# A change to a kernel

A Trainium2 kernel in raw Bass. Each change is traced through the code before it is run; then its result is given, and at the end why.

## The inputs

From the reference program:

~~~python
kernel_name = 'mk_early_fusion_d1_tok_img768_r4_7822e2'
~~~

The reference program's inputs, by name, type and shape:

~~~text
x: float32 [32, 3, 224, 224]
txt: float32 [32, 128, 192]
L0_tok_W_lin: float32 [192, 768]
L0_tok_b_lin: float32 [192]
L0_tok_cls_token: float32 [1, 192]
L0_attn_qkv_w: float32 [3, 192, 192]
L0_attn_c_proj_w: float32 [192, 192]
L0_ffn_shared_gate: float32 [192, 384]
L0_ffn_shared_up: float32 [192, 384]
L0_ffn_shared_down: float32 [384, 192]
L0_ffn_routed_gate: float32 [3, 192, 384]
L0_ffn_routed_up: float32 [3, 192, 384]
L0_ffn_routed_down: float32 [3, 384, 192]
L0_ffn_router_w: float32 [192, 3]
L0_ffn_routing_bias: float32 [3]
~~~

## The kernel

This version passes the check below. Parts that the changes do not touch are left out, as marked.

~~~python
from contextlib import ExitStack
import concourse.bass as bass
from concourse import mybir
F32 = mybir.dt.float32
F32R = mybir.dt.float32r
I32 = mybir.dt.int32
ALU = mybir.AluOpType
ACT = mybir.ActivationFunctionType
AX_X = mybir.AxisListType.X
BATCH, CHANNELS, IMAGE = 32, 3, 224
GRID = 14
PATCH = IMAGE // GRID
PATCH_DIM = CHANNELS * PATCH * PATCH
PATCHES = GRID * GRID
TXT, DIM = 128, 192
HEADS, HEAD_DIM = 12, 16
EXPERTS, INNER = 3, 384
FFNS = EXPERTS + 1
TOKENS = 1 + PATCHES + TXT
LN_EPS, RMS_EPS, ATTN_SCALE = 1e-5, 1.1920928955078125e-07, 0.12
RSQRT_MAGIC = 0x5F3759DF
RSQRT_STEPS = 11
P = 128
H = 64
KT = PATCH_DIM // P
TILES = 3
# ... lines 27 to 31 left out
COLS = 2 * P + COLS2
COLS1 = COLS - P
TILE_AT = [0, P, 2 * P]
TILE_COLS = [P, P, COLS2]
QK = 2 * DIM
REST = DIM - P
WIDE = DIM + REST
BLOCKS = DIM // H
PAIRS = HEADS // 2
GROUP = 4
GROUPS = HEADS // GROUP
SLOT = 32
HALF_V = DIM // 2
QV = DIM + HALF_V
P_LAST = COLS
P_MID = COLS + COLS2
P_COLS = P_MID + COLS1
W_QKV, W_PROJ = 0, 3 * DIM
W_ROWS = 4 * DIM
R_COLS = EXPERTS + EXPERTS % 2
CHUNKS = INNER // P
UNITS = FFNS * CHUNKS
SUMS = 2 * FFNS
# ... lines 55 to 60 stand in the diff
class Signal:
    def __init__(self, sem, per_batch):
        self.sem, self.per_batch = sem, per_batch
    def at(self, batch, count):
        return self.per_batch * batch + count
def later(batch):
    return not (isinstance(batch, int) and batch == 0)
def build(nc, xp, txt, w_tok, bias, cls, w_a, w_b, w_ffn, w_route, w_down, b_router, rot_cos, rot_sin,
          mask, identity, out):
    with ExitStack() as ctx:
        def sb(name, shape, dt=F32):
            return ctx.enter_context(nc.sbuf_tensor(name, shape, dt))
        def signal(name, per_batch):
            return Signal(ctx.enter_context(nc.semaphore(name)), per_batch)
# ... lines 75 to 78 left out
        bias_rows = sb("bias_rows", [P, 2, DIM])
        router_bias = sb("router_bias", [R_COLS, 1])
        cos_t = sb("cos_t", [P, 2 * TILES, HEAD_DIM])
        sin_t = sb("sin_t", [P, 2 * TILES, HEAD_DIM // 2])
        causal = sb("causal", [P, P])
        power = sb("power", [P, 3, TILES])
        w_tok_s = sb("w_tok_s", [P, KT, DIM])
# ... lines 86 to 88 left out
        wf = sb("wf", [P, UNITS, BLOCKS, 2, P], F32R)
        wr = sb("wr", [P, BLOCKS, R_COLS], F32R)
        w_down_s = sb("w_down_s", [P, UNITS, DIM])
        x_s = sb("x_s", [P, KT, SEEN])
        h0 = sb("h0", [P, TILES, DIM])
# ... lines 94 to 96 left out
        rows = sb("rows", [P, TILES, BLOCKS, 2, H])
        xt = sb("xt", [P, 4, COLS], F32R)
        rms = sb("rms", [P, 4, TILES * 2 * HEADS])
        rotated = sb("rotated", [P, TILES * 2 * HEADS, HEAD_DIM])
        crossed = sb("crossed", [P, TILES * 2 * HEADS, HEAD_DIM // 2])
        q_split = sb("q_split", [P, TILES * HEADS, 4, HEAD_DIM], F32R)
        k_split = sb("k_split", [P, TILES * HEADS, 4, HEAD_DIM], F32R)
        v_ones = sb("v_ones", [P, 2, TILES, HEADS // 2, SLOT])
        residual = sb("residual", [P, TILES, DIM])
        qt = sb("qt", [P, PAIRS, COLS], F32R)
        kt = sb("kt", [P, PAIRS, COLS], F32R)
        probs = sb("probs", [P, HEADS, P_COLS])
        y_cols = sb("y_cols", [P, GROUPS, COLS])
        row_sum = sb("row_sum", [P, TILES, HEADS])
        h1 = sb("h1", [P, TILES, DIM])
        stats2 = sb("stats2", [P, TILES, 6])
        mean_var2 = sb("mean_var2", [P, TILES, 2])
        rstd2 = sb("rstd2", [P, 4, TILES])
        xt2 = sb("xt2", [P, BLOCKS, 2, COLS], F32R)
        route_e = sb("route_e", [P, COLS])
        route = sb("route", [P, 8, TILES, EXPERTS])
        tanh_g = sb("tanh_g", [P, 2, COLS])
        gated = sb("gated", [P, 2, COLS])
        ht = sb("ht", [P, UNITS, COLS])
        o = sb("o", [P, TILES, DIM])
        squares = sb("squares", [P, TILES * QK])
        wide = rows[:].rearrange("p t b a d -> p t (b a d)")[:, :, 0:WIDE]
        ps = ctx.enter_context(nc.psum_tensor("ps", [P, 8, 512], F32))
        GATE, UP = (2, 4, 6), (3, 5, 7)
# ... lines 126 to 140 left out
        n1_turned = signal("n1_turned", 2)
        qkv_done = signal("qkv_done", TILES)
        qk_turned = signal("qk_turned", 2 * PAIRS)
        score_done = signal("score_done", 2 * PAIRS)
        value_done = signal("value_done", GROUPS)
        y_turned = signal("y_turned", 1)
        yt_turned = signal("yt_turned", 2)
        proj_done = signal("proj_done", 2)
        n2_turned = signal("n2_turned", BLOCKS)
        unit_done = signal("unit_done", UNITS)
        down_done = signal("down_done", SUMS)
        router_done = signal("router_done", 1)
# ... lines 153 to 159 stand in the diff
        lo_copied = signal("lo_copied", 2)
        qt_kept = signal("qt_kept", PAIRS)
        exp_done = signal("exp_done", 2 * PAIRS)
        y_kept = signal("y_kept", GROUPS)
        yt_hi = signal("yt_hi", 2)
        n2_applied = signal("n2_applied", 1)
        xt2_hi = signal("xt2_hi", BLOCKS)
        route_exp = signal("route_exp", 1)
        tanh_done = signal("tanh_done", UNITS)
        h0_ready = signal("h0_ready", 2)
        n1_moments = signal("n1_moments", 1)
# ... lines 171 to 182 stand in the diff
        h1_ready = signal("h1_ready", 1)
        n2_moments = signal("n2_moments", 1)
        n2_root = signal("n2_root", 3)
        n2_ready = signal("n2_ready", 1)
        xt2_lo = signal("xt2_lo", BLOCKS)
        route_seen = signal("route_seen", 1)
        gate_used = signal("gate_used", UNITS)
# ... lines 190 to 196 stand in the diff
        def shaped(view, dims, offset=0):
            return bass.AP(view.tensor, view.offset + offset, [list(view.ap[0]), *dims])
        def accumulator(e, t):
            return ps[0:TILE_COLS[t], (6 if e == 1 else 4) + t // 2, (t % 2) * DIM:(t % 2 + 1) * DIM]
        def qkv_part(t, at, width):
            return ps[:, QKV_BANK[t]:QKV_BANK[t] + 2, at:at + width]
        raw = probs[:].rearrange("p a b -> p (a b)")
        raw_a, raw_b = raw[:, 0:W_ROWS], raw[:, W_ROWS:2 * W_ROWS]
        raw_r = raw[:, 2 * W_ROWS:2 * W_ROWS + BLOCKS * R_COLS].rearrange("p (b c) -> p b c", c=R_COLS)
        in_ht = shaped(ht[:], [[BLOCKS * P, SPLIT_AT[3]], [P, BLOCKS], [1, P]])
        raw_f = [in_ht[:, SPLIT_AT[j]:SPLIT_AT[j + 1]] for j in range(3)]
        raw_f += [shaped(spare[:], [[BLOCKS * P, 1], [P, BLOCKS], [1, P]]) for spare in (tanh_g, gated)]
        block = ctx.enter_context(nc.Block())
        def turns(engine, turn, last=BATCH - 2):
# ... lines 211 to 219 left out
        def _(sp):
            sp.dma_start(w_tok_s[:], w_tok).then_inc(s_tok, 16)
            sp.dma_start(x_s[:], xp[0]).then_inc(x_loaded.sem, 16)
            sp.dma_start(bias_rows[1:P, 0, :], bias.partition_broadcast(P - 1)).then_inc(s_const, 16)
            sp.dma_start(bias_rows[0:SEEN1, 1, :], bias.partition_broadcast(SEEN1)).then_inc(s_const, 16)
# ... lines 225 to 229 left out
            sp.dma_start(cos_t[:], rot_cos).then_inc(s_const, 16)
            sp.dma_start(sin_t[:], rot_sin).then_inc(s_const, 16)
            sp.dma_start(causal[:], mask).then_inc(s_const, 16)
            sp.dma_start(router_bias[:], b_router).then_inc(s_const, 16)
# ... lines 234 to 239 left out
            def turn(i, E, L, A, F):
                b0, b1, b2, b3 = i + 2, i + 1, i, i - 1
                if L:
                    if A:
                        sp.wait_ge(h1_ready.sem, h1_ready.at(b2, 1))
# ... lines 245 to 247 left out
                if E:
                    sp.wait_ge(n1_applied.sem, n1_applied.at(b1, 1))
# ... lines 250 to 255 left out
                if F:
                    sp.wait_ge(summed.sem, summed.at(b3, SUMS))
                    sp.dma_start(out[b3, 0:2 * P, :].rearrange("(t p) d -> p t d", p=P), o[:, 0:2, :]).then_inc(stored.sem, 16)
                    sp.dma_start(out[b3, 2 * P:TOKENS, :], o[0:REAL2, 2, :]).then_inc(stored.sem, 16)
# ... lines 260 to 265 left out
        def _(pe):
            def mm(dst, lhs, rhs, first, last):
                return nc.tensor.matmul(dst, lhs, rhs, start=first, stop=last)
            def turned(dst, src, n):
                return nc.tensor.transpose(dst, src, ident[0:n, 0:n])
            def tile_cols(t):
                return slice(TILE_AT[t], TILE_AT[t] + TILE_COLS[t])
            def split_by_rows(dst, act_t, cols, w0, w1):
                w = slice(w0, w1)
                dst = dst[0:cols.stop - cols.start]
                mm(dst, act_t[:, 0, cols], wa_hi[:, w], True, False)
                mm(dst, act_t[:, 0, cols], wa_lo[:, w], False, False)
                mm(dst, act_t[:, 1, cols], wa_hi[:, w], False, False)
                mm(dst, act_t[:, 2, cols], wb[:, w], False, False)
                return mm(dst, act_t[:, 3, cols], wb[:, w], False, True)
            def turn_wide(half, bank, done):
                for t in range(TILES):
                    n = TILE_COLS[t]
                    last = turned(ps[:, bank + half, tile_cols(t)], wide[0:n, t, half * P:half * P + P], n)
                last.then_inc(done.sem, 1)
            def embed(b):
                pe.wait_ge(x_loaded.sem, x_loaded.at(b, 16))
                for t, n in enumerate((P, SEEN1)):
                    for j in range(KT):
                        last = mm(ps[0:n, EMBED_BANK, t * DIM:(t + 1) * DIM], x_s[:, j, t * P:t * P + n],
                                  w_tok_s[:, j, :], j == 0, j == KT - 1)
                last.then_inc(embedded.sem, 1)
            def unit(k, b, L, A):
                if k == 0:
                    pe.wait_ge(xt2_hi.sem, xt2_hi.at(b, BLOCKS))
                    pe.wait_ge(xt2_lo.sem, xt2_lo.at(b, BLOCKS))
                    pe.wait_ge(route_seen.sem, route_seen.at(b, 1))
                    if L:
                        pe.wait_ge(h0_ready.sem, h0_ready.at(b + 2, 2))
                elif k == 1:
                    if later(b):
                        pe.wait_ge(summed.sem, summed.at(b - 1, SUMS))
# ... lines 303 to 309 stand in the diff
                    for w, x in ((0, 0), (0, 1), (1, 0)):
                        first, last = j + w + x == 0, j == BLOCKS - 1 and w == 1
                        mm(ps[:, GATE[k % 3], 0:COLS], wf[0:H, k, j, w, :], xt2[0:H, j, x, :], first, last)
                        done = mm(ps[:, UP[k % 3], 0:COLS], wf[H:P, k, j, w, :], xt2[H:P, j, x, :], first, last)
                done.then_inc(unit_done.sem, 1)
            def score(n, b):
                p = n // 2
                if n:
# ... lines 318 to 324 stand in the diff
                        mm(ps[:, j, 0:COLS], kt[r, p, 0:P], qt[r, p, :], True, True)
                    else:
                        last = mm(ps[:, j, 0:COLS1], kt[r, p, P:2 * P], qt[r, p, P:COLS], True, True)
                if n % 2 == 0:
                    for j in range(2):
                        r = slice(H * j, H * j + H)
                        last = mm(ps[0:COLS2, j, P_LAST:P_MID], kt[r, p, tile_cols(2)], qt[r, p, tile_cols(2)], True, True)
# ... lines 332 to 348 stand in the diff
                pe.wait_ge(n1_applied.sem, n1_applied.at(b, 1))
                if F:
                    pe.wait_ge(h_ready.sem, h_ready.at(b - 2, UNITS))
                for half in range(2):
                    turn_wide(half, XT_BANK, n1_turned)
            def y_to_rows(b):
                pe.wait_ge(y_kept.sem, y_kept.at(b, GROUPS))
                for t in range(TILES):
                    n = TILE_COLS[t]
                    for g in range(GROUPS):
                        last = turned(ps[0:n, t, g * P:(g + 1) * P], y_cols[:, g, tile_cols(t)], P)
                last.then_inc(y_turned.sem, 1)
            def project_qkv(t, b, A):
                if t == 0:
                    pe.wait_ge(xt_hi.sem, xt_hi.at(b, 2))
                    pe.wait_ge(xt_lo.sem, xt_lo.at(b, 2))
                    if A:
                        pe.wait_ge(y_ready.sem, y_ready.at(b - 1, 1))
                split_by_rows(ps[:, QKV_BANK[t], 0:QV], xt, tile_cols(t), W_QKV, W_QKV + QV)
                split_by_rows(ps[:, QKV_BANK[t] + 1, 0:QV], xt, tile_cols(t), W_QKV + QV,
                              W_QKV + 2 * QV).then_inc(qkv_done.sem, 1)
            def y_to_cols(b, F):
                pe.wait_ge(y_ready.sem, y_ready.at(b, 1))
                if F:
                    pe.wait_ge(summed.sem, summed.at(b - 1, 2))
                for half in range(2):
                    turn_wide(half, YT_BANK, yt_turned)
            def project_y(b):
                pe.wait_ge(yt_hi.sem, yt_hi.at(b, 2))
                pe.wait_ge(yt_lo.sem, yt_lo.at(b, 2))
                for t in range(TILES):
                    last = split_by_rows(ps[:, PROJ_BANK + t // 2, (t % 2) * DIM:(t % 2 + 1) * DIM], xt, tile_cols(t),
                                         W_PROJ, W_PROJ + DIM)
                    if t:
                        last.then_inc(proj_done.sem, 1)
            def norm2_turn(b):
                pe.wait_ge(n2_applied.sem, n2_applied.at(b, 1))
                for j in range(BLOCKS):
                    for t in range(TILES):
                        n = TILE_COLS[t]
                        x = rows[0:n, t, j].rearrange("p a d -> p (a d)")
                        last = turned(ps[:, N2_BANK[j], tile_cols(t)], x, n)
                    last.then_inc(n2_turned.sem, 1)
            def qk_turn(n, b):
                m, bank = n // 2, KEEP_BANK[n % 4]
                if n == 0:
# ... lines 395 to 402 stand in the diff
                    last = nc.tensor.transpose(ps[:, bank, tile_cols(t)].bitcast(F32R), x, ident_r[0:c, 0:c])
                last.then_inc(qk_turned.sem, 1)
            def router(b):
                pe.wait_ge(xt2_hi.sem, xt2_hi.at(b, BLOCKS))
                pe.wait_ge(xt2_lo.sem, xt2_lo.at(b, BLOCKS))
                for j in range(BLOCKS):
                    for x in range(2):
                        last = mm(ps[0:R_COLS, ROUTER_BANK, 0:COLS], wr[:, j, :], xt2[:, j, x, :],
                                  j + x == 0, j + x == BLOCKS)
                last.then_inc(router_done.sem, 1)
            def route_turn(b):
                pe.wait_ge(route_exp.sem, route_exp.at(b, 1))
                for t in range(TILES):
                    n = TILE_COLS[t]
                    last = turned(ps[0:n, ROUTE_BANK, t * P:(t + 1) * P], route_e[:, tile_cols(t)], P)
                last.then_inc(route_turned.sem, 1)
            def down(e, t, b):
                if t == 0 and e == 0:
                    pe.wait_ge(h_ready.sem, h_ready.at(b, UNITS))
                for c in range(CHUNKS):
                    last = mm(accumulator(e, t), ht[:, CHUNKS * e + c, tile_cols(t)], w_down_s[:, CHUNKS * e + c, :],
                              c == 0, c == CHUNKS - 1)
                if t:
                    last.then_inc(down_done.sem, 1)
            def turn(i, E, L, A, F):
                b0, b1, b2, b3 = i + 2, i + 1, i, i - 1
                for k in range(UNITS):
                    if F:
                        unit(k, b3, L, A)
                    if A:
                        score(k, b2)
# ... lines 434 to 445 stand in the diff
                if L:
                    for t in range(TILES):
                        project_qkv(t, b1, A)
# ... lines 449 to 462 stand in the diff
                    pe.wait_ge(summed.sem, summed.at(b3, 2))
# ... lines 464 to 471 stand in the diff
                    pe.wait_ge(summed.sem, summed.at(b3, 4))
                if A:
                    norm2_turn(b2)
                if F:
                    pe.wait_ge(summed.sem, summed.at(b3, 6))
                    down(3, 0, b3)
                    down(3, 1, b3)
                if A:
                    router(b2)
                if F:
                    down(3, 2, b3)
                if A:
                    route_turn(b2)
                if L:
                    for n in range(2 * PAIRS):
# ... lines 487 to 500 left out
        def _(act):
            def copy(dst, src):
                return nc.scalar.activation(dst, src, ACT.Copy)
            def scaled(dst, src, coef, t):
                return nc.scalar.activation(dst, src, ACT.Identity, bias=coef[:, 3, t:t + 1], scale=coef[:, 0, t:t + 1])
            def tanh(k, b):
# ... lines 507 to 509 left out
                nc.scalar.activation(tanh_g[:, k % 2, :], ps[:, GATE[k % 3], 0:COLS], ACT.Tanh,
                                     scale=0.5).then_inc(tanh_done.sem, 1)
            def exp(n, b):
                p = 2 * (n // 2)
                act.wait_ge(score_done.sem, score_done.at(b, n + 1))
                if n % 2 == 0:
                    dst, src = probs[:, p:p + 2, 0:P_MID], ps[:, 0:2, 0:P_MID]
                else:
                    dst, src = probs[:, p:p + 2, P_MID:P_COLS], ps[:, 0:2, 0:COLS1]
                nc.scalar.activation(dst, src, ACT.Exp, scale=ATTN_SCALE).then_inc(exp_done.sem, 1)
            def keep_high(h, dst, bank, turned, b, done):
                act.wait_ge(turned.sem, turned.at(b, h + 1))
                copy(dst, ps[:, bank, 0:COLS]).then_inc(done.sem, 1)
            def turn(i, E, L, A, F):
                b0, b1, b2, b3 = i + 2, i + 1, i, i - 1
                for k in range(UNITS):
                    if F:
# ... lines 527 to 542 stand in the diff
                    for t in range(TILES):
                        act.wait_ge(qkv_done.sem, qkv_done.at(b1, t + 1))
                        raw_qk = shaped(rotated[:], [[TILES * DIM, 2], [1, DIM]], t * DIM)
# ... lines 546 to 554 stand in the diff
                    act.wait_ge(n2_ready.sem, n2_ready.at(b2, 1))
                    for t in range(TILES):
# ... lines 557 to 581 stand in the diff
        @block.gpsimd
        def _(pool):
            def mask_last(p, b):
                pool.wait_ge(exp_done.sem, exp_done.at(b, 2 * p + 1))
                d = probs[0:REAL2, 2 * p:2 * p + 2, P_LAST:P_MID]
                nc.gpsimd.tensor_tensor(d, d, shaped(causal[0:REAL2], [[0, 2], [1, COLS2]]), ALU.mult).then_inc(masked.sem, 1)
            def mask_full(p, b):
                pool.wait_ge(exp_done.sem, exp_done.at(b, 2 * p + 2))
                d = shaped(probs[:], [[P_COLS, 2], [P_MID, 2], [1, P]], 2 * p * P_COLS)
                nc.gpsimd.tensor_tensor(d, d, shaped(causal[:], [[0, 2], [0, 2], [1, P]]), ALU.mult).then_inc(masked.sem, 1)
            def inverse_root(b, moments, mv, coef, root, ready):
                pool.wait_ge(moments.sem, moments.at(b, 1))
                nc.gpsimd.tensor_tensor(coef[:, 1, :], mv[:, :, 1], power[:, 0, :], ALU.add).then_inc(root.sem, 1)
# ... lines 595 to 597 left out
                nc.gpsimd.tensor_tensor(coef[:, 2, :], mv[:, :, 0], coef[:, 0, :], ALU.mult).then_inc(root.sem, 1)
                pool.wait_ge(root.sem, root.at(b, 3))
                nc.gpsimd.tensor_tensor(coef[:, 3, :], coef[:, 2, :], power[:, 2, :], ALU.mult).then_inc(ready.sem, 1)
            def turn(i, E, L, A, F):
                for p in range(PAIRS):
# ... lines 603 to 609 stand in the diff
            for n, value in enumerate((LN_EPS, -0.5, -1.0)):
                nc.gpsimd.memset(power[:, n, :], value).then_inc(s_power, 1)
            pool.wait_ge(s_power, 3)
# ... lines 613 to 615 left out
        def _(dve):
            v = nc.vector
            def gate(k, b):
                dve.wait_ge(tanh_done.sem, tanh_done.at(b, k + 1))
                v.scalar_tensor_tensor(out=gated[:, k % 2, :], in0=tanh_g[:, k % 2, :], scalar=1.0,
                                       in1=ps[:, GATE[k % 3], 0:COLS], op0=ALU.add, op1=ALU.mult).then_inc(gate_used.sem, 1)
            def up(k, b):
                dve.wait_ge(gate_used.sem, gate_used.at(b, k + 1))
                v.tensor_tensor(ht[:, k, :], gated[:, k % 2, :], ps[:, UP[k % 3], 0:COLS], ALU.mult).then_inc(h_ready.sem, 1)
            def sum_up(n, b):
                e = n // 2
                dve.wait_ge(down_done.sem, down_done.at(b, n + 1))
                if n == 0 and later(b):
                    dve.wait_ge(stored.sem, stored.at(b - 1, 32))
                if e:
                    dve.wait_ge(summed.sem, summed.at(b, n - 1))
                for t in ((0, 1), (2,))[n % 2]:
                    c, d = TILE_COLS[t], accumulator(e, t)
                    if e == 0:
                        last = v.tensor_tensor(o[0:c, t, :], d, h1[0:c, t, :], ALU.add)
                    else:
                        last = v.scalar_tensor_tensor(out=o[0:c, t, :], in0=d, scalar=route[0:c, 6, t, e - 1:e],
                                                      in1=o[0:c, t, :], op0=ALU.mult, op1=ALU.add)
                last.then_inc(summed.sem, 1)
            def embed_sum(b):
                dve.wait_ge(embedded.sem, embedded.at(b, 1))
                if later(b):
                    dve.wait_ge(res_copied.sem, res_copied.at(b - 1, 16))
                    dve.wait_ge(n1_applied.sem, n1_applied.at(b - 1, 1))
                for t, n in enumerate((P, SEEN1)):
                    v.tensor_tensor(h0[0:n, t, :], ps[0:n, EMBED_BANK, t * DIM:(t + 1) * DIM],
                                    bias_rows[0:n, t, :], ALU.add).then_inc(h0_ready.sem, 1)
            def moments(x, st, chain, b, coef, mv, done):
# ... lines 649 to 654 left out
                    last = v.bn_aggr(mv[:, t, :], st[:, t, :])
                last.then_inc(done.sem, 1)
            def keep_low(h, dst, hi, bank, high, b, low):
# ... lines 658 to 704 stand in the diff
                dve.wait_ge(qk_hi.sem, qk_hi.at(b, a + 1))
                nrm = rotated[:, a * TILES * HEADS:(a + 1) * TILES * HEADS, :]
                split = (q_split, k_split)[a]
                v.tensor_tensor(split[:, :, 1, :], nrm, f32(split[:, :, 0, :]), ALU.subtract).then_inc(qk_lo.sem, 1)
            def divide_rows(b):
                dve.wait_ge(y_turned.sem, y_turned.at(b, 1))
                yr = ps[:, 0:TILES, 0:QK].rearrange("p t (h s) -> p t h s", h=HEADS)
                v.reciprocal(row_sum[:, 0:2, :], yr[:, 0:2, :, HEAD_DIM]).then_inc(row_chain.sem, 1)
                v.reciprocal(row_sum[0:COLS2, 2, :], yr[0:COLS2, 2, :, HEAD_DIM]).then_inc(row_chain.sem, 1)
                dve.wait_ge(row_chain.sem, row_chain.at(b, 2))
                for at, first in ((0, 0), (DIM, P // HEAD_DIM)):
                    n = HEADS - first
                    last = v.tensor_tensor(wide[:, :, at:at + n * HEAD_DIM].rearrange("p t (h d) -> p t h d", h=n),
                                           yr[:, :, first:HEADS, 0:HEAD_DIM],
                                           shaped(row_sum[:], [[HEADS, TILES], [1, n], [0, HEAD_DIM]], first), ALU.mult)
                last.then_inc(y_ready.sem, 1)
            def add_residual(b):
                dve.wait_ge(res_copied.sem, res_copied.at(b, 16))
                dve.wait_ge(proj_done.sem, proj_done.at(b, 1))
                v.tensor_tensor(h1[:, 0:2].rearrange("p t d -> p (t d)"), ps[:, PROJ_BANK, 0:QK],
                                residual[:, 0:2].rearrange("p t d -> p (t d)"), ALU.add)
                dve.wait_ge(proj_done.sem, proj_done.at(b, 2))
                v.tensor_tensor(h1[:, 2], ps[:, PROJ_BANK + 1, 0:DIM], residual[:, 2], ALU.add).then_inc(h1_ready.sem, 1)
            def route_sum(b):
                dve.wait_ge(route_turned.sem, route_turned.at(b, 1))
                e = shaped(ps[:], [[P, TILES], [1, EXPERTS]], ROUTE_BANK * 512)
                v.tensor_scalar(route[:, 1], e, 1.0, None, ALU.add).then_inc(route_seen.sem, 1)
            def route_pick(n, b):
# ... lines 733 to 740 left out
                if n == 1:
# ... lines 742 to 744 left out
                    last = v.tensor_tensor(keep[1], s[1], s[2], ALU.is_ge)
                elif n == 2:
                    v.tensor_tensor(keep[0], s[0], m[0], ALU.is_ge)
                    v.tensor_tensor(keep[1], keep[1], m[1], ALU.max)
                    last = v.tensor_tensor(keep[2], s[2], m[2], ALU.is_gt)
                elif n == 3:
                    last = v.tensor_tensor(route[:, 5], route[:, 2], route[:, 3], ALU.mult)
                elif n == 4:
                    last = v.tensor_reduce(route[:, 4, :, 0], route[:, 5], AX_X, ALU.add)
                elif n == 5:
                    last = v.reciprocal(route[:, 4, :, 1], route[:, 4, :, 0])
                elif n == 6:
                    total = shaped(route[:, 4, :, 1:2], [[EXPERTS, TILES], [0, EXPERTS]])
                    last = v.tensor_tensor(route[:, 6], route[:, 5], total, ALU.mult)
                last.then_inc(pick_chain.sem, 1)
            def turn(i, E, L, A, F):
                b0, b1, b2, b3 = i + 2, i + 1, i, i - 1
                if F and later(b3):
                    sum_up(6, b3 - 1)
                    sum_up(7, b3 - 1)
                for k in range(UNITS):
                    if F:
                        gate(k, b3)
                        up(k, b3)
                    if k == 1 and L:
                        dve.wait_ge(txt_loaded.sem, txt_loaded.at(b1, 32))
                        dve.wait_ge(h0_ready.sem, h0_ready.at(b1, 2))
                        moments(h0, stats, stats_chain, b1, rstd, mean_var, n1_moments)
# ... lines 773 to 830 stand in the diff
            v.memset(ps[:], 0.0).then_inc(s_clear, 1)
            v.memset(v_ones[:], 1.0)
            v.memset(row_sum[:], 1.0)
            v.memset(route_e[:], 0.0)
            dve.wait_ge(s_const, 16 * 8)
            v.tensor_scalar(router_bias[:], router_bias[:], -1.0, None, ALU.mult)
# ... lines 837 to 854 left out
            v.tensor_scalar(w_down_s[:], w_down_s[:], 0.5, None, ALU.mult).then_inc(s_halve, 1)
# ... lines 856 to 858 left out
            sum_up(6, BATCH - 1)
            sum_up(7, BATCH - 1)
def kernel(x, txt, L0_tok_W_lin, L0_tok_b_lin, L0_tok_cls_token, L0_attn_qkv_w, L0_attn_c_proj_w,
# ... lines 862 to 870 left out
    w_tok = np.asarray(L0_tok_W_lin).T.reshape(KT, P, DIM).transpose(1, 0, 2)
# ... lines 872 to 913 left out
~~~

## The check

Each version is built for the chip and then run in the instruction-level simulator with its race detector on. The run must end, and the outputs must be finite and agree with the reference within bounds. A version can fail by a data race, a semaphore race, a deadlock, NaN or inf, wrong values, a read of memory that it has not written, or a refusal by the build. The simulator fills memory that was never written with NaN and refuses most reads of bytes that still belong to an earlier tile.

## Change 1, to the kernel above

~~~diff
--- before.py
+++ after.py
@@ -55,6 +55,8 @@
 SPLIT_AT = [0, 4, 8, 10, 11, 12]
 QKV_BANK = [6, 0, 2]
 N2_BANK = [3, 6, 7]
+VALUE_BANK = [2, 3, 0]
+K_BY_DVE = 3
 KEEP_BANK = [6, 7, 0, 1]
 XT_BANK, YT_BANK, EMBED_BANK, ROUTER_BANK, ROUTE_BANK, PROJ_BANK = 6, 4, 2, 0, 3, 0
 SPLIT_PARTS = len(SPLIT_AT) - 1
@@ -153,7 +155,7 @@
         route_turned = signal("route_turned", 1)
         n1_applied = signal("n1_applied", 1)
         xt_hi = signal("xt_hi", 2)
-        squared = signal("squared", 1)
+        squared = signal("squared", TILES)
         qk_kept = signal("qk_kept", TILES)
         v_kept = signal("v_kept", TILES)
         qk_hi = signal("qk_hi", 2)
@@ -171,12 +173,13 @@
         n1_root = signal("n1_root", 3)
         n1_ready = signal("n1_ready", 1)
         xt_lo = signal("xt_lo", 2)
-        rot_crossed = signal("rot_crossed", 2)
-        rot_scaled = signal("rot_scaled", 1)
+        rot_crossed = signal("rot_crossed", 2 * TILES)
+        rot_scaled = signal("rot_scaled", TILES)
         rot_added = signal("rot_added", 1)
         rot_ready = signal("rot_ready", 1)
         qk_lo = signal("qk_lo", 2)
-        kt_kept = signal("kt_kept", PAIRS)
+        kt_kept = signal("kt_kept", K_BY_DVE)
+        kt_kept2 = signal("kt_kept2", PAIRS - K_BY_DVE)
         masked = signal("masked", 2 * PAIRS)
         y_ready = signal("y_ready", 1)
         yt_lo = signal("yt_lo", 2)
@@ -190,7 +193,7 @@
         h_ready = signal("h_ready", UNITS)
         summed = signal("summed", SUMS)
         stats_chain = signal("stats_chain", 1)
-        rms_chain = signal("rms_chain", 2 + RSQRT_STEPS)
+        rms_chain = signal("rms_chain", 3 + RSQRT_STEPS)
         row_chain = signal("row_chain", 2)
         stats2_chain = signal("stats2_chain", 1)
         pick_chain = signal("pick_chain", 7)
@@ -303,7 +306,7 @@
                 elif k == 2:
                     if A:
                         pe.wait_ge(qt_kept.sem, qt_kept.at(b + 1, PAIRS - 1))
-                        pe.wait_ge(kt_kept.sem, kt_kept.at(b + 1, PAIRS - 1))
+                        pe.wait_ge(kt_kept2.sem, kt_kept2.at(b + 1, PAIRS - 1 - K_BY_DVE))
                 else:
                     pe.wait_ge(h_ready.sem, h_ready.at(b, k - 2))
                 for j in range(BLOCKS):
@@ -318,7 +321,8 @@
                     pe.wait_ge(exp_done.sem, exp_done.at(b, n))
                 else:
                     pe.wait_ge(qt_kept.sem, qt_kept.at(b, PAIRS))
-                    pe.wait_ge(kt_kept.sem, kt_kept.at(b, PAIRS))
+                    pe.wait_ge(kt_kept.sem, kt_kept.at(b, K_BY_DVE))
+                    pe.wait_ge(kt_kept2.sem, kt_kept2.at(b, PAIRS - K_BY_DVE))
                 for j in range(2):
                     r = slice(H * j, H * j + H)
                     if n % 2 == 0:
@@ -332,17 +336,18 @@
                 last.then_inc(score_done.sem, 1)
             def value(g, b, F):
                 if g == 0:
+                    pe.wait_ge(v_kept.sem, v_kept.at(b, TILES))
+                    if F:
+                        pe.wait_ge(h_ready.sem, h_ready.at(b - 1, UNITS - 2))
+                elif g == 2:
                     pe.wait_ge(exp_done.sem, exp_done.at(b, 2 * PAIRS))
-                    pe.wait_ge(v_kept.sem, v_kept.at(b, TILES))
-                if g == 2 and F:
-                    pe.wait_ge(h_ready.sem, h_ready.at(b - 1, 10))
                 pe.wait_ge(masked.sem, masked.at(b, 4 * g + 4))
                 for t in range(TILES):
                     k = REAL2 if t == 2 else P
                     at = [0, P_MID, P_LAST][t]
                     for j in range(GROUP):
                         head = GROUP * g + j
-                        last = mm(ps[SLOT * j:SLOT * j + SLOT, g, TILE_AT[t]:COLS], v_ones[0:k, head // 6, t, head % 6, :],
+                        last = mm(ps[SLOT * j:SLOT * j + SLOT, VALUE_BANK[g], TILE_AT[t]:COLS], v_ones[0:k, head // 6, t, head % 6, :],
                                   probs[0:k, head, at:at + COLS - TILE_AT[t]], t == 0, t == TILES - 1)
                 last.then_inc(value_done.sem, 1)
             def norm1_turn(b, F):
@@ -395,8 +400,12 @@
                     pe.wait_ge(qk_hi.sem, qk_hi.at(b, 2))
                     pe.wait_ge(lo_copied.sem, lo_copied.at(b, 2))
                 if n >= 4:
-                    kept = kt_kept if n % 2 else qt_kept
-                    pe.wait_ge(kept.sem, kept.at(b, m - 1))
+                    if n % 2 == 0:
+                        pe.wait_ge(qt_kept.sem, qt_kept.at(b, m - 1))
+                    elif m - 1 <= K_BY_DVE:
+                        pe.wait_ge(kt_kept.sem, kt_kept.at(b, m - 1))
+                    else:
+                        pe.wait_ge(kt_kept2.sem, kt_kept2.at(b, m - 1 - K_BY_DVE))
                 for t in range(TILES):
                     c, heads = TILE_COLS[t], slice(t * HEADS + 2 * m, t * HEADS + 2 * m + 2)
                     x = (q_split, k_split)[n % 2][0:c, heads].rearrange("p h s d -> p (h s d)")
@@ -434,12 +443,12 @@
                 if A:
                     for g in range(GROUPS):
                         value(g, b2, F)
+                if F:
+                    down(0, 0, b3)
+                if A:
+                    y_to_rows(b2)
                 if L:
                     norm1_turn(b1, F)
-                if F:
-                    down(0, 0, b3)
-                if A:
-                    y_to_rows(b2)
                 if F:
                     down(0, 1, b3)
                     down(0, 2, b3)
@@ -449,14 +458,12 @@
                 if A:
                     y_to_cols(b2, F)
                 if F and L:
-                    pe.wait_ge(qk_kept.sem, qk_kept.at(b1, 1))
-                    pe.wait_ge(v_kept.sem, v_kept.at(b1, 1))
+                    pe.wait_ge(squared.sem, squared.at(b1, 1))
                 if F:
                     for t in range(TILES):
                         down(1, t, b3)
                 if A and L:
-                    pe.wait_ge(qk_kept.sem, qk_kept.at(b1, 2))
-                    pe.wait_ge(v_kept.sem, v_kept.at(b1, 2))
+                    pe.wait_ge(squared.sem, squared.at(b1, 2))
                 if A:
                     project_y(b2)
                 if F:
@@ -464,8 +471,7 @@
                     for t in range(TILES):
                         down(2, t, b3)
                 if L:
-                    pe.wait_ge(qk_kept.sem, qk_kept.at(b1, 3))
-                    pe.wait_ge(v_kept.sem, v_kept.at(b1, 3))
+                    pe.wait_ge(squared.sem, squared.at(b1, 3))
                 if E:
                     embed(b0)
                 if F:
@@ -527,16 +533,20 @@
                         tanh(k, b3)
                     if A:
                         exp(k, b2)
-                    if L and k == 9:
-                        act.wait_ge(n1_ready.sem, n1_ready.at(b1, 1))
-                        for t in range(TILES):
+                    if L and k >= 6:
+                        t = (k - 6) // 2
+                        if k == 6:
+                            act.wait_ge(n1_ready.sem, n1_ready.at(b1, 1))
+                        if k % 2 == 0:
                             scaled(wide[:, t, 0:DIM], h0[:, t, :], rstd, t)
+                        else:
                             last = scaled(wide[:, t, DIM:WIDE], h0[:, t, P:DIM], rstd, t)
-                        last.then_inc(n1_applied.sem, 1)
+                        if k == UNITS - 1:
+                            last.then_inc(n1_applied.sem, 1)
                 if A:
                     for g in range(GROUPS):
                         act.wait_ge(value_done.sem, value_done.at(b2, g + 1))
-                        copy(y_cols[:, g, :], ps[:, g, 0:COLS]).then_inc(y_kept.sem, 1)
+                        copy(y_cols[:, g, :], ps[:, VALUE_BANK[g], 0:COLS]).then_inc(y_kept.sem, 1)
                 if L:
                     for h in range(2):
                         keep_high(h, xt[:, 2 * h, :], XT_BANK + h, n1_turned, b1, xt_hi)
@@ -546,9 +556,9 @@
                         copy(raw_qk, qkv_part(t, 0, DIM)).then_inc(qk_kept.sem, 1)
                         copy(v_ones[:, :, t, :, 0:HEAD_DIM],
                              qkv_part(t, DIM, HALF_V).rearrange("p a (h d) -> p a h d", d=HEAD_DIM)).then_inc(v_kept.sem, 1)
-                    act.wait_ge(qk_kept.sem, qk_kept.at(b1, TILES))
-                    nc.scalar.activation(squares[:], shaped(rotated[:], [[1, TILES * QK]]), ACT.Square,
-                                         scale=HEAD_DIM ** -0.5).then_inc(squared.sem, 1)
+                        sq = shaped(squares[:], [[TILES * DIM, 2], [1, DIM]], t * DIM)
+                        nc.scalar.activation(sq, qkv_part(t, 0, DIM), ACT.Square,
+                                             scale=HEAD_DIM ** -0.5).then_inc(squared.sem, 1)
                 if A:
                     for h in range(2):
                         keep_high(h, xt[:, 2 * h, :], YT_BANK + h, yt_turned, b2, yt_hi)
@@ -557,25 +567,30 @@
                         twice = shaped(h1[:], [[H, BLOCKS], [0, 2], [1, H]], t * DIM)
                         last = scaled(rows[:, t], twice, rstd2, t)
                     last.then_inc(n2_applied.sem, 1)
+                if A:
+                    for j in range(BLOCKS):
+                        keep_high(j, xt2[:, j, 0, :], N2_BANK[j], n2_turned, b2, xt2_hi)
                 if L:
                     act.wait_ge(rot_ready.sem, rot_ready.at(b1, 1))
                     n = TILES * HEADS
                     for a, split in enumerate((q_split, k_split)):
                         copy(split[:, :, 0:4:2 + a, :], shaped(rotated[:], [[HEAD_DIM, n], [0, 2], [1, HEAD_DIM]],
                                                                a * n * HEAD_DIM)).then_inc(qk_hi.sem, 1)
+                if A:
+                    act.wait_ge(router_done.sem, router_done.at(b2, 1))
+                    nc.scalar.activation(route_e[0:R_COLS, :], ps[0:R_COLS, ROUTER_BANK, 0:COLS], ACT.Exp, scale=-1.0,
+                                         bias=router_bias[:, 0:1]).then_inc(route_exp.sem, 1)
+                if L:
                     for a, split in enumerate((q_split, k_split)):
                         act.wait_ge(qk_lo.sem, qk_lo.at(b1, a + 1))
                         copy(split[:, :, 3 - a, :], f32(split[:, :, 1, :])).then_inc(lo_copied.sem, 1)
-                if A:
-                    for j in range(BLOCKS):
-                        keep_high(j, xt2[:, j, 0, :], N2_BANK[j], n2_turned, b2, xt2_hi)
-                    act.wait_ge(router_done.sem, router_done.at(b2, 1))
-                    nc.scalar.activation(route_e[0:R_COLS, :], ps[0:R_COLS, ROUTER_BANK, 0:COLS], ACT.Exp, scale=-1.0,
-                                         bias=router_bias[:, 0:1]).then_inc(route_exp.sem, 1)
                 if L:
                     for m in range(PAIRS):
                         act.wait_ge(qk_turned.sem, qk_turned.at(b1, 2 * m + 1))
                         copy(qt[:, m, :], ps[:, KEEP_BANK[2 * m % 4], 0:COLS]).then_inc(qt_kept.sem, 1)
+                        if m >= K_BY_DVE:
+                            act.wait_ge(qk_turned.sem, qk_turned.at(b1, 2 * m + 2))
+                            copy(kt[:, m, :], ps[:, KEEP_BANK[(2 * m + 1) % 4], 0:COLS]).then_inc(kt_kept2.sem, 1)
             act.wait_ge(s_halve, 1)
             first_turns(turn)
             turns(act, turn)
@@ -603,7 +618,7 @@
                     if A:
                         mask_last(p, i)
                         mask_full(p, i)
-                    if L and p == 2:
+                    if L and p == 1:
                         inverse_root(i + 1, n1_moments, mean_var, rstd, n1_root, n1_ready)
                 if A:
                     inverse_root(i, n2_moments, mean_var2, rstd2, n2_root, n2_ready)
@@ -658,47 +673,47 @@
                 dve.wait_ge(high.sem, high.at(b, h + 1))
                 v.tensor_tensor(dst, ps[:, bank, 0:COLS], f32(hi), ALU.subtract).then_inc(low.sem, 1)
             quarter, half = HEAD_DIM // 4, HEAD_DIM // 2
-            def rotate(b):
-                rot = rotated[:].rearrange("p (t h) d -> p t h d", t=2 * TILES)
-                cross = crossed[:].rearrange("p (t h) d -> p t h d", t=2 * TILES)
-                dve.wait_ge(qk_kept.sem, qk_kept.at(b, TILES))
+            def rotate(t, b):
+                rot = shaped(rotated[:], [[TILES * DIM, 2], [HEAD_DIM, HEADS], [1, HEAD_DIM]], t * DIM)
+                dve.wait_ge(qk_kept.sem, qk_kept.at(b, t + 1))
                 for a in range(2):
-                    s = shaped(sin_t[:], [[half, 2 * TILES], [0, HEADS], [1, quarter]], a * quarter)
-                    v.tensor_tensor(cross[:, :, :, a * quarter:(a + 1) * quarter],
-                                    rot[:, :, :, half * (1 - a):half * (1 - a) + quarter], s,
+                    s = shaped(sin_t[:], [[0, 2], [0, HEADS], [1, quarter]], t * half + a * quarter)
+                    cross = shaped(crossed[:], [[TILES * DIM // 2, 2], [half, HEADS], [1, quarter]],
+                                   t * DIM // 2 + a * quarter)
+                    v.tensor_tensor(cross, rot[:, :, :, half * (1 - a):half * (1 - a) + quarter], s,
                                     ALU.mult).then_inc(rot_crossed.sem, 1)
-                c = shaped(cos_t[:], [[HEAD_DIM, 2 * TILES], [0, HEADS], [1, HEAD_DIM]])
-                dve.wait_ge(rot_crossed.sem, rot_crossed.at(b, 2))
-                dve.wait_ge(squared.sem, squared.at(b, 1))
+                c = shaped(cos_t[:], [[0, 2], [0, HEADS], [1, HEAD_DIM]], t * HEAD_DIM)
+                dve.wait_ge(rot_crossed.sem, rot_crossed.at(b, 2 * t + 2))
                 v.tensor_tensor(rot, rot, c, ALU.mult).then_inc(rot_scaled.sem, 1)
+            def rms_sum(t0, n, b):
+                dve.wait_ge(squared.sem, squared.at(b, t0 + n))
+                src = shaped(squares[:], [[TILES * DIM, 2], [HEAD_DIM, n * HEADS], [1, HEAD_DIM]], t0 * DIM)
+                dst = shaped(rms[:, 1, :], [[TILES * HEADS, 2], [1, n * HEADS]], t0 * HEADS)
+                v.tensor_reduce(dst, src, AX_X, ALU.add).then_inc(rms_chain.sem, 1)
             def rotate_add(b):
                 r = shaped(rotated[:], [[HEAD_DIM, TILES * 2 * HEADS], [half, 2], [1, quarter]])
                 cr = crossed[:].rearrange("p h (a d) -> p h a d", a=2)
-                dve.wait_ge(rot_scaled.sem, rot_scaled.at(b, 1))
+                dve.wait_ge(rot_scaled.sem, rot_scaled.at(b, TILES))
                 v.tensor_tensor(r, r, cr, ALU.add).then_inc(rot_added.sem, 1)
             def rms_step(n, b):
                 x, y, tmp = rms[:, 1, :], rms[:, 0, :], rms[:, 2, :]
+                dve.wait_ge(rms_chain.sem, rms_chain.at(b, n + 2))
                 if n == 0:
-                    dve.wait_ge(squared.sem, squared.at(b, 1))
-                    last = v.tensor_reduce(x, squares[:].rearrange("p (h d) -> p h d", d=HEAD_DIM), AX_X, ALU.add)
+                    last = v.tensor_scalar(x, x, RMS_EPS, None, ALU.add)
+                elif n == 1:
+                    last = v.tensor_scalar(y.bitcast(I32), x.bitcast(I32), 1, None, ALU.logical_shift_right)
+                elif n == 2:
+                    last = v.tensor_scalar(y.bitcast(I32), y.bitcast(I32), -1.0, float(RSQRT_MAGIC), ALU.mult, ALU.add)
+                elif n % 3 == 0:
+                    last = v.tensor_tensor(tmp, y, y, ALU.mult)
+                elif n % 3 == 1:
+                    last = v.scalar_tensor_tensor(out=tmp, in0=tmp, scalar=-0.5, in1=x, op0=ALU.mult, op1=ALU.mult)
                 else:
-                    dve.wait_ge(rms_chain.sem, rms_chain.at(b, n))
-                    if n == 1:
-                        last = v.tensor_scalar(x, x, RMS_EPS, None, ALU.add)
-                    elif n == 2:
-                        last = v.tensor_scalar(y.bitcast(I32), x.bitcast(I32), 1, None, ALU.logical_shift_right)
-                    elif n == 3:
-                        last = v.tensor_scalar(y.bitcast(I32), y.bitcast(I32), -1.0, float(RSQRT_MAGIC), ALU.mult, ALU.add)
-                    elif n % 3 == 1:
-                        last = v.tensor_tensor(tmp, y, y, ALU.mult)
-                    elif n % 3 == 2:
-                        last = v.scalar_tensor_tensor(out=tmp, in0=tmp, scalar=-0.5, in1=x, op0=ALU.mult, op1=ALU.mult)
-                    else:
-                        last = v.scalar_tensor_tensor(out=y, in0=tmp, scalar=1.5, in1=y, op0=ALU.add, op1=ALU.mult)
+                    last = v.scalar_tensor_tensor(out=y, in0=tmp, scalar=1.5, in1=y, op0=ALU.add, op1=ALU.mult)
                 last.then_inc(rms_chain.sem, 1)
             def rms_scale(b):
                 dve.wait_ge(rot_added.sem, rot_added.at(b, 1))
-                dve.wait_ge(rms_chain.sem, rms_chain.at(b, 2 + RSQRT_STEPS))
+                dve.wait_ge(rms_chain.sem, rms_chain.at(b, 3 + RSQRT_STEPS))
                 scale = shaped(rms[:, 0, :], [[1, TILES * 2 * HEADS], [0, HEAD_DIM]])
                 v.tensor_tensor(rotated[:], rotated[:], scale, ALU.mult).then_inc(rot_ready.sem, 1)
             def low_part(a, b):
@@ -773,58 +788,53 @@
                 if F:
                     for n in range(7):
                         route_pick(n, b3)
+                if A:
+                    divide_rows(b2)
                 if L:
                     for h in range(2):
                         keep_low(h, xt[:, 2 * h + 1, :], xt[:, 2 * h, :], XT_BANK + h, xt_hi, b1, xt_lo)
-                if A:
-                    divide_rows(b2)
                 if F:
                     sum_up(0, b3)
                     sum_up(1, b3)
                 if L:
-                    rotate(b1)
+                    rotate(0, b1)
+                    rotate(1, b1)
+                    rms_sum(0, 2, b1)
                 if A:
                     for h in range(2):
                         keep_low(h, xt[:, 2 * h + 1, :], xt[:, 2 * h, :], YT_BANK + h, yt_hi, b2, yt_lo)
                 if L:
+                    rotate(2, b1)
+                    rms_sum(2, 1, b1)
                     rms_step(0, b1)
-                    rms_step(1, b1)
-                    rotate_add(b1)
-                    rms_step(2, b1)
-                    rms_step(3, b1)
+                if F:
+                    sum_up(2, b3)
+                    sum_up(3, b3)
                 if A:
                     add_residual(b2)
                     dve.wait_ge(h1_ready.sem, h1_ready.at(b2, 1))
                     moments(h1, stats2, stats2_chain, b2, rstd2, mean_var2, n2_moments)
                 if L:
-                    rms_step(4, b1)
-                    rms_step(5, b1)
-                if F:
-                    sum_up(2, b3)
-                if L:
-                    rms_step(6, b1)
-                    rms_step(7, b1)
-                if F:
-                    sum_up(3, b3)
-                if L:
-                    for n in range(8, 2 + RSQRT_STEPS):
+                    for n in range(1, 1 + RSQRT_STEPS):
                         rms_step(n, b1)
-                    rms_scale(b1)
                 if F:
                     sum_up(4, b3)
                     sum_up(5, b3)
+                if L:
+                    rotate_add(b1)
+                    rms_scale(b1)
+                if A:
+                    for j in range(BLOCKS):
+                        keep_low(j, xt2[:, j, 1, :], xt2[:, j, 0, :], N2_BANK[j], xt2_hi, b2, xt2_lo)
                 if L:
                     low_part(0, b1)
                     low_part(1, b1)
                 if E:
                     embed_sum(b0)
                 if A:
-                    for j in range(BLOCKS):
-                        keep_low(j, xt2[:, j, 1, :], xt2[:, j, 0, :], N2_BANK[j], xt2_hi, b2, xt2_lo)
-                if A:
                     route_sum(b2)
                 if L:
-                    for m in range(PAIRS):
+                    for m in range(K_BY_DVE):
                         dve.wait_ge(qk_turned.sem, qk_turned.at(b1, 2 * m + 2))
                         v.tensor_copy(kt[:, m, :], ps[:, KEEP_BANK[(2 * m + 1) % 4], 0:COLS]).then_inc(kt_kept.sem, 1)
             v.memset(h0[:], 0.0).then_inc(s_clear, 1)
~~~

### Trace

1. Hunks in order.
- Constants `VALUE_BANK = [2, 3, 0]` and `K_BY_DVE = 3`.
- `squared` now counts 3 per batch, `rot_crossed` 6, `rot_scaled` 3, `rms_chain` 14. `kt_kept` counts 3, and a new `kt_kept2` counts 3.
- `unit` k=2 and `score` n=0 wait on the split K semaphores.
- `value` moves to banks 2, 3, 0. Its `exp_done` wait moves to g=2 and its `h_ready` wait to g=0.
- `qk_turn` waits use the split semaphores.
- PE order: `down(0, 0)` and `y_to_rows` now precede `norm1_turn`.
- PE waits `squared` t+1 instead of `qk_kept` and `v_kept`.
- ACT: the norm1 scaling of `wide` is spread over k=6..11, and `y_cols` copies read `VALUE_BANK`. Squares are taken from PSUM per tile, the xt2 copies and route exp move earlier, and K copies for m>=3 are added.
- Pool: norm1 `inverse_root` moves to p=1.
- DVE: `rotate` goes per tile, `rms_sum` is added and steps are renumbered. `divide_rows` moves before the xt `keep_low`, and the later work is reordered.

2. Value banks. Do groups 0 and 1 hit a live bank? Units use `GATE[k%3]`/`UP[k%3]`: unit 9 uses 2/3, unit 10 uses 4/5, unit 11 uses 6/7. g=0 waits `h_ready.at(b - 1, UNITS - 2)` = 10, so `up(9)` has finished with banks 2 and 3. Scores use banks 0 and 1, and g=2 takes bank 0 after `exp_done` 12. Closed with F. Without F, the last bank 2 reader is `embed_sum` of the previous turn, issued on DVE before its K copies. `score(0)` waits `kt_kept` 3, and the Trainium skill calls the VectorE queue strict FIFO.

3. Probabilities for g=0. `masked.at(b, 4)` needs both masks of pairs 0 and 1. `mask_full` waits `exp_done` 2p+2, which is 4 for p=1, so heads 0..3 are written and masked. g=1 needs 8, heads 4..7. Closed by `masked`.

4. K split. `qk_turn` n=9 has m=4, m-1=3, so it waits `kt_kept` 3: m=2 is out of that bank. n=11 has m=5, m-1=4, so it waits `kt_kept2` 1: m=3 is out. For n=5, m-1=1 and `kt_kept` 1 means m=0 is out. Unit 2 waits `kt_kept2` 5-3=2, so m=4 is out of bank 7. Increments per batch are 3 and 3, and each semaphore has one incrementing engine. The counts agree.

5. RMS chain. `rms_sum(0,2)` and `rms_sum(2,1)` give 2. Steps 0..11 wait n+2 = 2..13 and each adds 1, giving 14 = 3+11. Source per half is n*12 groups of 16 and destination n*12 values, so the shapes agree. Step 3 is y*y, step 4 the -0.5 product and step 5 the update; 6..8 and 9..11 repeat it. That is three Newton rounds, as before (old steps 4..12).

6. `rotate(t)`: base `t * DIM`, outer step 576 over q and k, 12 heads, 16 values. The cross base is t*96 with outer step 288. The waits `2 * t + 2` give 2, 4, 6. The cosine rows use offset t*16 with a zero step over q/k. The old table had 2*TILES rows, whose q and k halves are presumably equal; the host lines are left out, so this stays open and small.

7. Square from PSUM: ACT reads banks 6/7, 0/1, 2/3 and writes fp32 SBUF, which is legal. PE's `squared` t+1 comes from the last ACT instruction of that tile, after both copies on the same FIFO engine. Overwriting `squares` next batch follows the ACT wait on `rot_ready`, which comes after the sums on DVE. Closed.

8. Earlier ACT writes of `wide`. At k=6 ACT overwrites `rows`, last read by the previous turn's `norm2_turn`. ACT passed `n2_turned` in `keep_high(j, xt2...)` there. Pool provides `n1_ready` after p=1, which needs `exp_done` 4, and DVE gives the moments at k=1. No cycle.

9. Order around `wide`, in a turn with A and L. PE now issues:
`y_to_rows(b2)`, ending `last.then_inc(y_turned.sem, 1)`, then
`norm1_turn(b1, F)`, whose `turn_wide` reads `wide[0:n, t, half * P:half * P + P]` for six transposes.
DVE now issues `divide_rows(b2)` ahead of the xt `keep_low`. It waits `y_turned.at(b, 1)`, takes two reciprocals, waits its own `row_chain`, then writes `wide[:, :, at:at + n * HEAD_DIM]`. Both use the one view `wide` of `rows`. Question: what holds the write until the norm1 transposes have read?

10. `y_turned` fires at the last y transpose, before any `norm1_turn` transpose in PE order, so it says nothing about them. `row_chain` is incremented by DVE alone. `n1_turned` is waited by ACT in `keep_high`, and its result `xt_hi` reaches DVE only in `keep_low`, which now comes after `divide_rows`. Everything DVE did before (`sum_up` 6 and 7, gate, up, moments, route_pick) belongs to earlier stages. `divide_rows` is printed in full and holds no other wait. In the old order `norm1_turn` preceded `y_to_rows` on PE, and matmuls complete in program order per the Trainium skill, so `y_turned` covered the reads. That cover is gone.

11. First occurrence by hand: i=0, with b2=0, b1=1, and F false. ACT finishes `wide` for batch 1 at k=11 (`n1_applied` 2). PE runs value, then `y_to_rows(0)`, so `y_turned`=1. PE then begins six transposes of `wide` for batch 1 while DVE, after two short reciprocals, writes batch 0's attention rows into the same bytes. No semaphore path joins the two. It recurs on every later turn with A and L, in all 128 partitions. With F, the `h_ready` wait in `norm1_turn` delays PE at most, and does not order DVE after it.

12. Turn i=-1 (E, L only) has no `divide_rows`, so nothing earlier trips on this. The reverse side, `y_to_cols` reading `wide`, waits `y_ready` and is fine. Banks 0, 1, 2 of `y_to_rows` are free, since `y_kept` 3 covers the copies, and `project_qkv` waits `y_ready`.

13. Deadlock in the reorder? ACT issues xt2 high copies, waits `rot_ready`, copies `qk_hi`, then waits `router_done`. DVE runs `rms_scale`, then `keep_low` of xt2, then `low_part`. PE runs `norm2_turn`, then router after `summed` 6, which `sum_up(4)`/`sum_up(5)` meet before. `sum_up(2)`/`sum_up(3)` need `down(1, t)`, which PE issues before `project_y`. No cycle appears.

14. Weighing: one fault is found, the unordered write of `wide` by `divide_rows` against the reads of `norm1_turn`. It exists on every schedule from turn i=0 and the race detector should meet it before any output is compared. Wrong values would be the consequence if it went undetected. The forecast is a data race.

Verdict before the run: it fails with a data race (chance of passing: 3 in 100).

### Result

The version failed with a data race.

~~~text
RaceCondition: Single-core race (core 0)
WRITE(rows) without proper synchronization with prior op READ(rows) which is PE instruction #178, but this WRITE is only synchronized with PE instructions through #177.
Prior Instruction I-418 :  PE Matmult wait:S[n1_applied]>=2 out=[dt.float32@ps_set+3072:[[4096, 128], [1, 128]]] in=[dt.float32@ident_set:[[128, 128], [1, 128]], dt.float32@rows_set:[[1152, 128], [1, 128]]] start_tensor_calc=True stop_tensor_calc=True is_transpose=True tile_size=(128, 128) tile_position=(0, 0) 
Current Instruction I-4085 : DVE TensorTensor wait:S[row_chain]>=2 out=[dt.float32@rows_set:[[1152, 128], [384, 3], [1, 192]]] in=[dt.float32@ps_set:[[4096, 128], [512, 3], [32, 12], [1, 16]], dt.float32@row_sum_set:[[36, 128], [1, 36], [0, 16]]] op=AluOpType.mult 
  Fil
~~~

## Trying a fix

Steps 9 to 11 found this fault. The READ is PE transpose I-418, #178, under `n1_applied` >= 2; the WRITE is DVE I-4085, the multiply of `divide_rows`, covered only through #177. A repair can make DVE wait for both `norm1_turn` halves. The message is cut at its end.

~~~diff
--- before.py
+++ after.py
@@ -790,4 +790,6 @@
                         route_pick(n, b3)
                 if A:
+                    if L:
+                        dve.wait_ge(n1_turned.sem, n1_turned.at(b1, 2))
                     divide_rows(b2)
                 if L:
~~~

`n1_turned` at 2 for `b1` follows all six transposes, so the write of `wide` comes after their reads, and both new orders stay. Without L no norm1 transposes exist and no wait is added. PE reaches them needing only `y_kept`, `n1_applied` and, with F, `h_ready`, all met without `divide_rows`, so no cycle appears. The bank reuses in the printed lines recount as ordered. Left-out lines and the cosine table's assumed equal halves remain a modest risk. Chance of passing: 88 in 100.

The patched version passed the check.

The pass confirms that waiting for `n1_turned` 2 orders the write of `wide` and that both new issue orders can stay; the patched version was not run on a chip. The patch cures the fault. It also holds back the two reciprocals of `divide_rows`, which touch no `wide`. By the code, the same wait after the `row_chain` one would order the write without holding them back; that placement was not run. The bank recounts were not tested separately.

## Why change 1 failed

The deciding rule is the one the message applies: a compute write must be synchronized with every earlier read of its bytes by another engine. A wait on the increment of a compute instruction covers the compute that the incrementing engine issued up to the increment, and what that engine had itself waited for by then, but nothing that it issues later. Before the change the norm1 transposes stood ahead of that increment.

A chip can be harmed: the skill's architecture page calls unsynced concurrent access to the same memory a real hazard, and late transposes would read attention rows. How often that would happen was not measured.

The trace in hindsight. The forecast of a data race was right, and steps 9 to 11 decided it. The message prints the `n1_applied` count of 2 that step 11 derives; the batch numbers are the trace's own.

Step 12 gives "`y_kept` 3 covers the copies", which leaves out bank 1. Its last reader is `exp(11)`, earlier on ACT, so the conclusion holds. Step 12 also names turn i=-1 as "E, L only", which rests on left-out lines.

Step 6 left the q and k halves of the cosine table open. The patched version leaves that code as it was and passed, so the simulator settles that doubt for this check, as it does the bank, count and deadlock doubts of steps 2 to 5 and 13.

To carry over. When two producer blocks on one engine are swapped, list every buffer that the block now issued later reads or writes, and check whether the semaphore raised by the other block used to order those accesses before a conflicting access of another engine.
